# Second buffer for the score tiles, with the per-slab schedule of the scalar and tensor engines rearranged

A Trainium2 kernel in raw Bass, reviewed for correctness before it was run.

## The reference

~~~python
import numpy as np
import jax
import jax.numpy as jnp
def _softmax(x, axis=-1):
    return jax.nn.softmax(x, axis=axis)
def _gelu(x):
    return jax.nn.gelu(x, approximate=True)
def _silu(x):
    return jax.nn.silu(x)
def _sigmoid(x):
    return jax.nn.sigmoid(x)
def _layernorm(x, axis=-1, eps=1e-05):
    m = jnp.mean(x, axis=axis, keepdims=True)
    v = jnp.var(x, axis=axis, keepdims=True)
    return (x - m) / jnp.sqrt(v + eps)
def _scatter_add(tgt, idx, src, axis=0):
    return tgt.at[idx].add(src)
def _segment_sum(src, seg, n):
    return jax.ops.segment_sum(src, seg, n)
kernel_name = 'mk_seq_postln_d1_jaxref_r8_af33ec'
def setup_inputs(seed: int=0):
    np.random.seed(seed)
    _w = jnp.asarray
    def _L0_attn_setup():
        import jax, jax.numpy as jnp
        import numpy as np
        B, S, D = (4, 512, 128)
        key = jax.random.key(seed)
        ks = jax.random.split(key, 7)
        scale = 1.0 / np.sqrt(D)
        return {'x': jax.random.normal(ks[0], (B, S, D), dtype=jnp.float32), 'W_in': jax.random.normal(ks[1], (D, D), dtype=jnp.float32) * scale, 'W_select': jax.random.normal(ks[2], (D, D), dtype=jnp.float32) * scale, 'W_gate': jax.random.normal(ks[3], (D, D), dtype=jnp.float32) * scale, 'W_out': jax.random.normal(ks[4], (D, D), dtype=jnp.float32) * scale, 'W_delta': jax.random.normal(ks[5], (D, D), dtype=jnp.float32) * scale, 'log_a': jax.random.normal(ks[6], (D,), dtype=jnp.float32) * 0.1}
    _L0_attn_in = _L0_attn_setup()
    def _L0_ffn_setup():
        import jax, jax.numpy as jnp
        import numpy as np
        TOPK = 8
        BN_EPS = 1e-05
        key = jax.random.key(seed)
        ks = jax.random.split(key, 5)
        b, n, d = (2, 128, 128)
        h, nk, kd = (8, 32, 128)
        ne = nk * nk
        scale = 0.02
        return {'inputs': jax.random.normal(ks[0], (b, n, d), jnp.float32), 'gamma': jnp.ones((d,), jnp.float32), 'beta': jnp.zeros((d,), jnp.float32), 'w_q': jax.random.normal(ks[1], (2 * h * kd, d), jnp.float32) * scale, 'keys': jax.random.normal(ks[2], (h, nk, 2, kd), jnp.float32) * scale, 'key_in': jax.random.normal(ks[3], (ne, d), jnp.float32) * scale, 'key_out': jax.random.normal(ks[4], (ne, d), jnp.float32) * scale}
    _L0_ffn_in = _L0_ffn_setup()
    _d = {'L0_attn_x': _L0_attn_in['x'], 'L0_attn_W_in': _L0_attn_in['W_in'], 'L0_attn_W_select': _L0_attn_in['W_select'], 'L0_attn_W_gate': _L0_attn_in['W_gate'], 'L0_attn_W_out': _L0_attn_in['W_out'], 'L0_attn_W_delta': _L0_attn_in['W_delta'], 'L0_attn_log_a': _L0_attn_in['log_a'], 'L0_ffn_gamma': _L0_ffn_in['gamma'], 'L0_ffn_beta': _L0_ffn_in['beta'], 'L0_ffn_w_q': _L0_ffn_in['w_q'], 'L0_ffn_keys': _L0_ffn_in['keys'], 'L0_ffn_key_in': _L0_ffn_in['key_in'], 'L0_ffn_key_out': _L0_ffn_in['key_out']}
    _x0 = _d['L0_attn_x']
    _d['L0_attn_x'] = jax.random.normal(jax.random.fold_in(jax.random.key(seed), 1), (4, 1024, 128), dtype=_x0.dtype)
    del _x0
    return _d
def reference(L0_attn_x, L0_attn_W_in, L0_attn_W_select, L0_attn_W_gate, L0_attn_W_out, L0_attn_W_delta, L0_attn_log_a, L0_ffn_gamma, L0_ffn_beta, L0_ffn_w_q, L0_ffn_keys, L0_ffn_key_in, L0_ffn_key_out):
    def _L0_attn_ref(x, W_in, W_select, W_gate, W_out, W_delta, log_a):
        import jax, jax.numpy as jnp
        import numpy as np
        B, S, D = (4, 512, 128)
        a_base = jax.nn.sigmoid(log_a).astype(x.dtype)
        delta = jnp.maximum(jax.nn.softplus(jnp.einsum('bsd,ed->bse', x, W_delta)), 0.0001)
        decay = jnp.exp(-delta * a_base)
        update = jax.nn.sigmoid(jnp.einsum('bsd,ed->bse', x, W_select)) * jnp.tanh(jnp.einsum('bsd,ed->bse', x, W_in))
        gate = jax.nn.sigmoid(jnp.einsum('bsd,ed->bse', x, W_gate))
        def step(state, inputs):
            dec_t, upd_t = inputs
            state = dec_t * state + upd_t
            return (state, state)
        init = jnp.zeros((x.shape[0], x.shape[2]), dtype=x.dtype)
        _, states = jax.lax.scan(step, init, (decay.transpose(1, 0, 2), update.transpose(1, 0, 2)))
        states = states.transpose(1, 0, 2)
        out = gate * states
        y = jnp.einsum('bsd,ed->bse', out, W_out)
        return y
    def _L0_ffn_ref(inputs, gamma, beta, w_q, keys, key_in, key_out):
        import jax, jax.numpy as jnp
        import numpy as np
        TOPK = 8
        BN_EPS = 1e-05
        b, n, d = inputs.shape
        h, nk, _, kd = keys.shape
        k = TOPK
        x = inputs.reshape(b * n, d)
        mu = jnp.mean(x, axis=0)
        var = jnp.mean(jnp.square(x - mu), axis=0)
        xn = (x - mu) * jax.lax.rsqrt(var + BN_EPS) * gamma + beta
        q = (xn @ w_q.T).reshape(b, n, 2, h, kd).transpose(2, 0, 1, 3, 4)
        sim = jnp.einsum('pbnhd,hkpd->pbnhk', q, keys)
        s, i = jax.lax.top_k(sim, k)
        sx, sy = (s[0], s[1])
        ix, iy = (i[0], i[1])
        all_scores = (sx[..., :, None] + sy[..., None, :]).reshape(b, n, h, k * k)
        all_idx = (ix[..., :, None] * nk + iy[..., None, :]).reshape(b, n, h, k * k)
        scores, pk = jax.lax.top_k(all_scores, k)
        idx = jnp.take_along_axis(all_idx, pk, axis=-1)
        w_down = key_in[idx]
        w_up = key_out[idx]
        o = jnp.einsum('bnd,bnhkd->bnhk', inputs, w_down)
        o = jax.nn.gelu(o, approximate=False) * jax.nn.softmax(scores, axis=-1)
        return jnp.einsum('bnhk,bnhkd->bnd', o, w_up)
    x = L0_attn_x
    x = _layernorm(x + _L0_attn_ref(x, L0_attn_W_in, L0_attn_W_select, L0_attn_W_gate, L0_attn_W_out, L0_attn_W_delta, L0_attn_log_a), axis=-1)
    x = _layernorm(x + _L0_ffn_ref(x, L0_ffn_gamma, L0_ffn_beta, L0_ffn_w_q, L0_ffn_keys, L0_ffn_key_in, L0_ffn_key_out), axis=-1)
    return x
_drawn_inputs = setup_inputs
def setup_inputs(seed=0):
    import zlib
    import numpy as np
    out = dict(_drawn_inputs(seed))
    spreads = {'L0_ffn_gamma': (1.0, 0.6), 'L0_ffn_beta': (0.0, 0.8)}
    factors = {'L0_attn_log_a': 7.388,
     'L0_ffn_w_q': 8.0,
     'L0_ffn_keys': 8.0,
     'L0_ffn_key_in': 8.0,
     'L0_ffn_key_out': 8.0}
    for name, (base, spread) in spreads.items():
        noise = np.random.default_rng([zlib.crc32(name.encode()), seed]).standard_normal(out[name].shape)
        drawn = base * np.exp(spread * noise) if base else spread * noise
        out[name] = jnp.asarray(drawn.astype(out[name].dtype))
    for name, factor in factors.items():
        out[name] = (out[name] * factor).astype(out[name].dtype)
    return out
~~~

## The kernel before

This version passed the check below.

Parts that the change does not touch are left out, as marked.

~~~python
from contextlib import ExitStack
import concourse.bass as bass
from concourse import mybir
ALU = mybir.AluOpType
ACT = mybir.ActivationFunctionType
AX_X = mybir.AxisListType.X
F32 = mybir.dt.float32
F16 = mybir.dt.float16
U16 = mybir.dt.uint16
U32 = mybir.dt.uint32
I32 = mybir.dt.int32
P = 128
LN_EPS = 1e-5
BN_EPS = 1e-5
W_SCALE = 2.0 ** 14
RANK = 4096.0
CODE_BASE = 128
def seqffn_kernel(nc, x, w_in, w_select, w_gate, w_out, w_delta, log_a, gamma, beta, w_q, keys,
                  key_in, key_out, out):
    B, S, D = x.shape
    H, NK, _, KD = keys.shape
    NE = NK * NK
    TOPK = 8
    T = B * S // P
    CH = 4
    CW = CH * P
    NCH = T // CH
    GR = 4
    NG = NCH // GR
    ROW_CH = S // CW
    ROWS = 2 * H
    RH = 2 * H
    NCAND = 20
    SL = H * TOPK
    NS = T // 2
    SW = 2 * P
    NI, NJ = 64, 16
    JR = NJ // 2
    assert D == P and KD == P and NK == 32 and H == 8 and NE == NI * NJ and GR % ROW_CH == 0
    x_v = x.rearrange("b (n p e) d -> p (b n) e d", p=P, e=2)
    out_v = out.rearrange("b (n p e) d -> p (b n) e d", p=P, e=2)
    with ExitStack() as ctx:
        def sb(name, shape, dt=F32):
            return ctx.enter_context(nc.sbuf_tensor(name, shape, dt))
        def sem(name):
            return ctx.enter_context(nc.semaphore(name))
        psum = ctx.enter_context(nc.psum_tensor("psum", [P, 8 * 512], F32))
        def bank(i):
            return psum[:, i * 512:(i + 1) * 512]
        ident = sb("ident", [P, P])
        ident16 = sb("ident16", [P, P], F16)
        iota_i = sb("iota_i", [P, NI + NJ, 2], I32)
        iota = sb("iota", [P, NI + NJ, 2], F16)
        eps = sb("eps", [P, 1])
        cols = sb("cols", [P, 3])
        a_base = sb("a_base", [P, 1])
        neg_a = sb("neg_a", [P, 1])
        nat = sb("nat", [P, 17, P])
        trn = sb("trn", [P, 17, P])
        ko = sb("ko", [P, NJ, P])
        msim = sb("msim", [P, ROWS * NK])
        wq = sb("wq", [P, ROWS, P])
        arena = sb("arena", [P, 24576])
        xT, absd, ex1, lnd, relu, sp, decay, tin, sel, gate, states, outg = (
            arena[:, i * GR * CW:(i + 1) * GR * CW].rearrange("p (k w) -> p k w", k=GR) for i in range(12))
        st1 = sb("st1", [P, T, 6])
        mv1 = sb("mv1", [P, T, 2])
        rstd1 = sb("rstd1", [P, T])
        x1 = sb("x1", [P, T, P])
        x1T = sb("x1T", [P, T * P])
        bst = sb("bst", [P, NCH, 6])
        bmv = sb("bmv", [P, 2])
        bsd = sb("bsd", [P, 1])
        bsc = sb("bsc", [P, 2])
        xn = sb("xn", [P, 2, P])
        sims = sb("sims", [P, 2, ROWS, NK])
        vals = sb("vals", [P, 2, RH, TOPK])
        idx = sb("idx", [P, 2, RH, TOPK], U32)
        ixf = sb("ixf", [P, RH, TOPK])
        iyf = sb("iyf", [P, RH, TOPK])
        cand = sb("cand", [P, RH, NCAND])
        code = sb("code", [P, RH, NCAND])
        top = sb("top", [P, RH, TOPK])
        dif = sb("dif", [P, RH, NCAND])
        ex = sb("ex", [P, RH * NCAND])
        above = sb("above", [P, RH, NCAND])
        sgn = sb("sgn", [P, RH * NCAND])
        words = sb("words", [P, 2, RH, NCAND])
        picked = sb("picked", [P, 2, RH, TOPK])
        exk = sb("exk", [P, RH, TOPK])
        zsum = sb("zsum", [P, RH])
        zinv = sb("zinv", [P, RH])
        wk = sb("wk", [P, RH, TOPK])
        codes = sb("codes", [P, 2, 2 * SL], U16)
        lists = sb("lists", [P, 4, 2 * SL], F16)
        listsT = sb("listsT", [P, 4, P], F16)
        XW, YW = P * NI // 2, P * NJ // 2
        hots = arena[:, 0:XW + 3 * YW].bitcast(F16)
        hotx = hots[:, 0:2 * XW].rearrange("p (g i s) -> p g i s", i=NI, s=2)
        hoty = hots[:, 2 * XW:2 * XW + 2 * YW].rearrange("p (g j s) -> p g j s", j=NJ, s=2)
        hotw = hots[:, 2 * XW + 2 * YW:].rearrange("p (w g j s) -> p w g j s", w=2, j=NJ, s=2)
        AW = NJ * P
        at_pn = XW + 3 * YW
        pn = arena[:, at_pn:at_pn + 2 * AW].rearrange("p (u j w) -> p u j w", u=2, j=NJ)
        at_gl = at_pn + 2 * AW
        gl = arena[:, at_gl:at_gl + 4 * AW].rearrange("p (u j w) -> p u j w", u=4, j=NJ)
        zf = nat[:, 0:CH, :]
        st2 = sb("st2", [P, CH, 6])
        mv2 = sb("mv2", [P, CH, 2])
        rstd2 = sb("rstd2", [P, CH])
        nmr2 = sb("nmr2", [P, CH])
        outb = nat[:, CH:2 * CH, :]
        words16 = words[:, :, :, :].rearrange("p w h c -> p w (h c)").bitcast(U16).rearrange(
            "p w (c s) -> p w c s", s=2)
        picked16 = picked[:, :, :, :].rearrange("p w h k -> p w (h k)").bitcast(U16).rearrange(
            "p w (k s) -> p w k s", s=2)
        ex16 = ex[:, :].bitcast(U16).rearrange("p (c s) -> p s c", s=2)
        exk16 = exk[:, :, :].rearrange("p h k -> p (h k)").bitcast(U16).rearrange(
            "p (k s) -> p s k", s=2)
        b_xT, b_delta, b_in, b_sel, b_gate = bank(0), (bank(1), bank(2)), bank(3), bank(4), bank(5)
        b_y1 = (bank(6), bank(7))
        b_w, b_m = (bank(7), bank(6), bank(0), bank(1), bank(2)), bank(0)
        b_x1T = tuple(bank(1 + i) for i in range(GR))
        b_sim, b_p, b_g = (bank(0), bank(1)), 2, (bank(4), bank(5))
        b_lists = bank(7)[:, 0:256].bitcast(F16)
        y2 = psum[:, 6 * 512:8 * 512].rearrange("p (e w) -> p e w", e=2)[:, :, 256:512].rearrange(
            "p e (m d) -> p e m d", m=2)
        names = """iota_done ld_w ld_wout ld_keys ld_rest ld_x0 ld_x1 ld_x2 ld_x3 ld_x4 ld_x5 ld_x6 ld_x7 c_ident c_iota
# ... lines 129 to 131 left out
            nrm x1T_mm x1T_evac bst_done bmv_done bsd_done bsd_inv bsc_half bsc_mu bsc_done
            xn_done sim_mm sims_ready vals_done idx_done ixf_done cand_done top_done dif_done ex_done
            lo_done code_done dt_done sgn_done hi_done picked_done exk_done codes_done z_done zinv_done
            wk_done whi_done wlo_done conv_done lists_mm lists_evac hoty_done hot_done
            p_mm p_evac g_mm gelu_done a_done a_tail y2_mm zf_done st2_done mv2_done sd2 rstd2_done nmr2_done
            out_done stored""".split()
        s = {n: sem(n) for n in names}
        W_GROUPS = ((0, 4), (4, 5), (5, 9), (9, 13), (13, 17))
# ... lines 140 to 147 left out
        def _(sp_eng):
            for c in range(NCH):
                sp_eng.dma_start(x1[:, c * CH:(c + 1) * CH, :].rearrange("p (m e) d -> p m e d", e=2),
                                 x_v[:, 2 * c:2 * c + 2]).then_inc(s[f"ld_x{c}"], 16)
# ... lines 152 to 163 left out
            sp_eng.dma_start(wq[:, :, :], w_q.rearrange("(r k) d -> k r d", k=P)).then_inc(s["ld_keys"], 16)
            for q in range(NCH):
                wait(sp_eng, "out_done", q + 1)
                sp_eng.dma_start(out_v[:, 2 * q:2 * q + 2],
                                 outb.rearrange("p (m e) d -> p m e d", e=2)).then_inc(s["stored"], 16)
            sp_eng.wait_ge(s["stored"], 16 * NCH)
        @block.gpsimd
        def _(pool):
# ... lines 172 to 198 left out
            def candidate_sums(m):
                wait(pool, "vals_done", m * 2 + 2)
                wait(pool, "top_done", m)
                wait(pool, "dt_done", m)
                vx, vy = vals[:, 0], vals[:, 1]
                pool.tensor_tensor(cand[:, :, 0:8], vx[:, :, 0:1].to_broadcast([P, RH, 8]), vy, ALU.add)
                pool.tensor_tensor(cand[:, :, 8:12], vx[:, :, 1:2].to_broadcast([P, RH, 4]), vy[:, :, 0:4], ALU.add)
# ... lines 206 to 214 left out
            def candidate_codes(m):
                wait(pool, "idx_done", m * 2 + 2)
                pool.tensor_copy(iyf[:, :, :], idx[:, 1])
                pool.tensor_scalar(ixf[:, :, :], idx[:, 0], float(CODE_BASE), float(NK), ALU.add, ALU.mult).then_inc(
                    s["ixf_done"], 1)
                wait(pool, "ixf_done", m + 1)
# ... lines 221 to 241 left out
            def weigh(m):
                wait(pool, "p_evac", m * 2 + 2)
                wait(pool, "gelu_done", (m // 2 + 1) * JR)
                for r in range(4):
                    js = slice(4 * r, 4 * r + 4)
                    pool.tensor_tensor(gl[:, m % 4, js], pn[:, m % 2, js], gl[:, m % 4, js],
                                       ALU.mult).then_inc(s["a_done"], 1)
            for m in range(NS + 1):
                if m < NS:
                    candidate_sums(m)
                if m >= 1:
                    halves(m - 1)
                if m >= 2:
                    weigh(m - 2)
                if m < NS:
                    candidate_codes(m)
                    over_eighth(m)
        @block.scalar
        def _(act):
# ... lines 261 to 264 left out
            def weights_out(g):
                lo, hi = W_GROUPS[g]
                act.wait_ge(s["w_trn"], g + 1)
                act.activation(trn[:, lo:hi, :], b_w[g][:, 0:(hi - lo) * P], ACT.Copy).then_inc(s["w_evac"], 1)
            weights_out(0)
            act.wait_ge(s["ld_rest"], 48)
# ... lines 271 to 283 left out
                    wait(act, "ln_done", c + 1 - GR)
                    act.activation(ex1[:, k], absd[:, k], ACT.Exp, scale=-1.0).then_inc(s["e_done"], 1)
                for k in range(GR):
                    c = g * GR + k
                    wait(act, "e_done", c + 1)
                    wait(act, "sp_raw", c + 1 - GR)
                    act.activation(lnd[:, k], ex1[:, k], ACT.Ln, bias=1.0).then_inc(s["ln_done"], 1)
                if g == 0:
                    weights_out(1)
                for k in range(GR):
                    c = g * GR + k
                    wait(act, "z_sel", c + 1)
                    wait(act, "upd_done", c + 1 - GR)
                    act.activation(sel[:, k], b_sel, ACT.Sigmoid).then_inc(s["sel_done"], 1)
                    wait(act, "z_gate", c + 1)
                    wait(act, "gated", c + 1 - GR)
                    act.activation(gate[:, k], b_gate, ACT.Sigmoid).then_inc(s["gate_done"], 1)
                for k in range(GR):
                    c = g * GR + k
                    wait(act, "sp_done", c + 1)
                    wait(act, "scan_done", c + 1 - GR)
                    act.activation(decay[:, k], sp[:, k], ACT.Exp, scale=neg_a[:, 0:1]).then_inc(s["decay_done"], 1)
            act.wait_ge(s["c_nega"], 1)
            for g in range(NG):
                group(g)
            for g in range(2, 5):
                weights_out(g)
            act.wait_ge(s["mv1_done"], 6)
            act.wait_ge(s["c_misc"], 1)
            act.activation(rstd1[:, :], mv1[:, :, 1], ACT.Sqrt, bias=eps[:, 0:1]).then_inc(s["sd1"], 1)
            act.wait_ge(s["m_mm"], 1)
            act.activation(msim[:, :], b_m, ACT.Copy).then_inc(s["m_evac"], 1)
            for c in range(NCH):
                wait(act, "x1T_mm", c + 1)
                act.activation(x1T[:, c * CW:(c + 1) * CW], b_x1T[c % GR], ACT.Copy).then_inc(s["x1T_evac"], 1)
            act.wait_ge(s["bmv_done"], 1)
            act.activation(bsd[:, :], bmv[:, 1:2], ACT.Sqrt, bias=eps[:, 0:1]).then_inc(s["bsd_done"], 1)
            act.wait_ge(s["bsc_done"], 1)
            act.wait_ge(s["x1T_evac"], NCH)
            def normed(m):
                wait(act, "sim_mm", m * 2)
                act.activation(xn[:, :, :].rearrange("d t (g e) -> d t g e", e=2),
                               x1T[:, m * SW:(m + 1) * SW].rearrange("d (e t g) -> d t g e", e=2, t=2),
                               ACT.Identity, bias=bsc[:, 1:2], scale=bsc[:, 0:1]).then_inc(s["xn_done"], 1)
            def sims_out(m):
                for t in range(2):
                    wait(act, "sim_mm", m * 2 + (t + 1))
                    wait(act, "idx_done", m * 2 - 1 + t)
                    act.activation(sims[:, t].rearrange("p r k -> p (r k)"), b_sim[t], ACT.Copy).then_inc(
                        s["sims_ready"], 1)
            def exps(m):
                wait(act, "dif_done", m + 1)
                wait(act, "lo_done", m)
                act.activation(ex[:, :], dif[:, :, :].rearrange("p h c -> p (h c)"), ACT.Exp).then_inc(s["ex_done"], 1)
            def low_halves(m):
                wait(act, "ex_done", m + 1)
                wait(act, "picked_done", m)
                act.activation(words16[:, :, :, 0], ex16, ACT.Copy).then_inc(s["lo_done"], 1)
            def signs(m):
                wait(act, "dt_done", m + 1)
                wait(act, "hi_done", m)
                act.activation(sgn[:, :], above[:, :, :].rearrange("p h c -> p (h c)"), ACT.Sign).then_inc(s["sgn_done"], 1)
            def convert(m):
                wait(act, "codes_done", m + 1)
                wait(act, "lists_mm", m)
                act.activation(lists[:, 0:2, :], codes[:, :, :], ACT.Copy).then_inc(s["conv_done"], 1)
            def lists_out(m):
                wait(act, "lists_mm", m + 1)
                wait(act, "hot_done", m * 2)
                act.activation(listsT[:, :, :].rearrange("p f t -> p (f t)"), b_lists, ACT.Copy).then_inc(s["lists_evac"], 1)
            def p_out(m, hf):
                wait(act, "p_mm", m * 2 + hf + 1)
                if hf == 0:
                    wait(act, "a_done", (m - 1) * 4)
                src = psum[:, b_p * 512:(b_p + 2) * 512].rearrange("p (t g j) -> p j t g", t=2, j=NJ)
                dst = pn[:, m % 2].rearrange("p j (t g) -> p j t g", t=2)[:, :, :, 32 * hf:32 * hf + 32]
                act.activation(dst, src, ACT.Copy, scale=1.0 / W_SCALE).then_inc(s["p_evac"], 1)
            def gelus(q):
                wait(act, "y2_mm", q * 2 - 2)
                for r in range(JR):
                    wait(act, "g_mm", q * JR + (r + 1))
                    act.activation(gl[:, (2 * q) % 4:(2 * q) % 4 + 2, 2 * r:2 * r + 2, :].rearrange("p m j w -> p j m w"),
                                   b_g[r % 2].rearrange("p (j m w) -> p j m w", j=2, m=2), ACT.Gelu).then_inc(
                                       s["gelu_done"], 1)
            def spread2(q):
                wait(act, "mv2_done", q + 1)
                wait(act, "nmr2_done", q)
                wait(act, "out_done", q)
                act.activation(rstd2[:, :], mv2[:, :, 1], ACT.Sqrt, bias=eps[:, 0:1]).then_inc(s["sd2"], 1)
            def norm_out(q):
                wait(act, "nmr2_done", q + 1)
                wait(act, "stored", q * 16)
                for t in range(CH):
                    end = act.activation(outb[:, t, :], zf[:, t, :], ACT.Identity, bias=nmr2[:, t:t + 1],
                                         scale=rstd2[:, t:t + 1])
                end.then_inc(s["out_done"], 1)
            normed(0)
            sims_out(0)
            normed(1)
            for m in range(NS + 1):
                if m >= 1:
                    signs(m - 1)
                if m >= 2:
                    p_out(m - 2, 1)
                if 2 <= m + 1 < NS:
                    normed(m + 1)
                if m < NS:
                    exps(m)
                if m >= 1:
                    convert(m - 1)
                if m < NS:
                    low_halves(m)
                if m >= 1:
                    lists_out(m - 1)
                if m % 2 and m < NS:
                    gelus(m // 2)
                if m + 1 < NS:
                    sims_out(m + 1)
                if m >= 4 and m % 2 == 0:
                    spread2(m // 2 - 2)
                    norm_out(m // 2 - 2)
                if m >= 1:
                    p_out(m - 1, 0)
            p_out(NS - 1, 1)
            spread2(NCH - 1)
            norm_out(NCH - 1)
        @block.vector
        def _(dve):
            dve.wait_ge(s["c_iota"], 1)
            dve.tensor_copy(iota[:, :, :], iota_i[:, :, :]).then_inc(s["iota_done"], 1)
            def evac_x(g, k):
                c = g * GR + k
                wait(dve, "xT_mm", c + 1)
                wait(dve, "z_gate", c + 1 - GR)
                dve.tensor_copy(by_parity(xT[:, k]), b_xT.rearrange("d (m e p) -> d m e p", m=2, e=2)).then_inc(
                    s["xT_evac"], 1)
            def positive_part(g, k):
                c = g * GR + k
                wait(dve, "abs_done", c + 1)
                wait(dve, "sp_raw", c + 1 - GR)
                dve.tensor_scalar(relu[:, k], b_delta[k % 2], 0.0, None, ALU.max).then_inc(s["relu_done"], 1)
            def softplus(g, k):
                c = g * GR + k
                wait(dve, "ln_done", c + 1)
                wait(dve, "relu_done", c + 1)
                wait(dve, "decay_done", c + 1 - GR)
                dve.tensor_tensor(sp[:, k], relu[:, k], lnd[:, k], ALU.add).then_inc(s["sp_raw"], 1)
                wait(dve, "sp_raw", c + 1)
                dve.tensor_scalar(sp[:, k], sp[:, k], 1e-4, None, ALU.max).then_inc(s["sp_done"], 1)
            def scan(g, k):
                c = g * GR + k
                wait(dve, "upd_done", c + 1)
                wait(dve, "decay_done", c + 1)
                wait(dve, "gated", c + 1 - GR)
                wait(dve, "scan_done", c)
                dve.tensor_tensor_scan(states[:, k], decay[:, k], tin[:, k],
                                       0.0 if k % ROW_CH == 0 else states[:, k - 1, CW - 1:CW],
                                       ALU.mult, ALU.add).then_inc(s["scan_done"], 1)
            def add_y(g, k):
                c = g * GR + k
                wait(dve, "y1_mm", c + 1)
                mine = x1[:, c * CH:(c + 1) * CH, :]
                dve.tensor_tensor(mine, b_y1[k % 2].rearrange("p (t d) -> p t d", t=CH), mine, ALU.add).then_inc(s["x1_sum"], 1)
                wait(dve, "x1_sum", c + 1)
                for t in range(CH):
                    dve.bn_stats(st1[:, c * CH + t, :], x1[:, c * CH + t, :]).then_inc(s["st1_done"], 1)
            evac_x(0, 0)
            for g in range(NG):
                for k in range(GR):
                    if k + 1 < GR:
                        evac_x(g, k + 1)
# ... lines 455 to 464 left out
            for k in range(GR):
                scan(NG - 1, k)
            for k in range(GR):
                add_y(NG - 1, k)
            dve.wait_ge(s["st1_done"], T)
            dve.tensor_tensor(mv1[:, :, 0], st1[:, :, 1], st1[:, :, 4], ALU.add).then_inc(s["mv1_done"], 1)
            dve.tensor_tensor(mv1[:, :, 1], st1[:, :, 1], st1[:, :, 4], ALU.subtract).then_inc(s["mv1_done"], 1)
            dve.tensor_tensor(rstd1[:, :], st1[:, :, 2], st1[:, :, 5], ALU.add).then_inc(s["mv1_done"], 1)
            dve.wait_ge(s["mv1_done"], 3)
            dve.tensor_scalar(mv1[:, :, 0], mv1[:, :, 0], 0.5, None, ALU.mult).then_inc(s["mv1_done"], 1)
            dve.scalar_tensor_tensor(out=mv1[:, :, 1], in0=mv1[:, :, 1], scalar=0.25, in1=mv1[:, :, 1],
                                     op0=ALU.mult, op1=ALU.mult).then_inc(s["mv1_done"], 1)
            dve.wait_ge(s["mv1_done"], 5)
            dve.scalar_tensor_tensor(out=mv1[:, :, 1], in0=rstd1[:, :], scalar=1.0 / D, in1=mv1[:, :, 1],
                                     op0=ALU.mult, op1=ALU.add).then_inc(s["mv1_done"], 1)
            dve.wait_ge(s["sd1"], 1)
            dve.reciprocal(rstd1[:, :], rstd1[:, :]).then_inc(s["rstd1_done"], 1)
            dve.wait_ge(s["rstd1_done"], 1)
            def norm_x1(c):
                for n in range(c * CH, (c + 1) * CH):
                    end = dve.tensor_scalar(x1[:, n, :], x1[:, n, :], mv1[:, n:n + 1, 0], rstd1[:, n:n + 1],
                                            ALU.subtract, ALU.mult)
                end.then_inc(s["nrm"], 1)
            def batch_stats(c):
                wait(dve, "x1T_evac", c + 1)
                dve.bn_stats(bst[:, c, :], b_x1T[c % GR]).then_inc(s["bst_done"], 1)
            for c in range(NCH):
                norm_x1(c)
                if c >= 2:
                    batch_stats(c - 2)
            batch_stats(NCH - 2)
            batch_stats(NCH - 1)
            dve.wait_ge(s["bst_done"], NCH)
            dve.bn_aggr(bmv[:, :], bst[:, :, :]).then_inc(s["bmv_done"], 1)
            dve.wait_ge(s["bsd_done"], 1)
            dve.reciprocal(bsd[:, :], bsd[:, :]).then_inc(s["bsd_inv"], 1)
            dve.wait_ge(s["bsd_inv"], 1)
            dve.tensor_tensor(bsc[:, 0:1], bsd[:, :], cols[:, 1:2], ALU.mult).then_inc(s["bsc_half"], 1)
            dve.wait_ge(s["bsc_half"], 1)
            dve.tensor_tensor(bsd[:, :], bsc[:, 0:1], bmv[:, 0:1], ALU.mult).then_inc(s["bsc_mu"], 1)
            dve.wait_ge(s["bsc_mu"], 1)
            dve.tensor_tensor(bsc[:, 1:2], cols[:, 2:3], bsd[:, :], ALU.subtract).then_inc(s["bsc_done"], 1)
            def greatest(m):
                for t in range(2):
                    wait(dve, "sims_ready", m * 2 + (t + 1))
                    for r in range(ROWS):
                        p, h = r // H, r % H
                        end = dve.max(vals[:, p, t * H + h, :], sims[:, t, r, :])
                    end.then_inc(s["vals_done"], 1)
            def indices(m):
                for t in range(2):
                    wait(dve, "vals_done", m * 2 + (t + 1))
                    for r in range(ROWS):
                        p, h = r // H, r % H
                        end = dve.max_index(idx[:, p, t * H + h, :], vals[:, p, t * H + h, :], sims[:, t, r, :])
                    end.then_inc(s["idx_done"], 1)
            def top_sums(m):
                wait(dve, "cand_done", m + 1)
                for r in range(RH):
                    end = dve.max(top[:, r, :], cand[:, r, :])
                end.then_inc(s["top_done"], 1)
            def pack(m):
                wait(dve, "code_done", m + 1)
                wait(dve, "sgn_done", m + 1)
                wait(dve, "picked_done", m)
                dve.scalar_tensor_tensor(
                    out=words16[:, :, :, 1],
                    in0=sgn[:, :].unsqueeze(1).to_broadcast([P, 2, RH * NCAND]), scalar=RANK,
                    in1=code[:, :, :].rearrange("p h c -> p (h c)").unsqueeze(1).to_broadcast([P, 2, RH * NCAND]),
                    op0=ALU.mult, op1=ALU.add).then_inc(s["hi_done"], 1)
            def pick(m):
                wait(dve, "lo_done", m + 1)
                wait(dve, "hi_done", m + 1)
                for w in range(2):
                    for r in range(RH):
                        end = dve.max(picked[:, w, r, :], words[:, w, r, :])
                end.then_inc(s["picked_done"], 1)
            def weights_and_codes(m):
                wait(dve, "conv_done", m)
                wait(dve, "picked_done", m + 1)
                dve.tensor_copy(exk16, picked16[:, :, :, 0]).then_inc(s["exk_done"], 1)
                dve.tensor_scalar(codes[:, 0, :], picked16[:, 0, :, 1], NE - NJ, None, ALU.bitwise_and)
                wait(dve, "exk_done", m + 1)
                dve.reduce_sum(zsum[:, :], exk[:, :, :], AX_X).then_inc(s["z_done"], 1)
                dve.tensor_scalar(codes[:, 1, :], picked16[:, 0, :, 1], NJ - 1, None,
                                  ALU.bitwise_and).then_inc(s["codes_done"], 1)
                wait(dve, "z_done", m + 1)
                dve.reciprocal(zinv[:, :], zsum[:, :]).then_inc(s["zinv_done"], 1)
                wait(dve, "zinv_done", m + 1)
                wait(dve, "wlo_done", m)
                dve.scalar_tensor_tensor(out=wk[:, :, :], in0=exk[:, :, :], scalar=W_SCALE,
                                         in1=zinv[:, :].unsqueeze(2).to_broadcast([P, RH, TOPK]), op0=ALU.mult,
                                         op1=ALU.mult).then_inc(s["wk_done"], 1)
            def hots_of(m, hf):
                at = slice(32 * hf, 32 * hf + 32)
                def spread(f, n):
                    v = listsT[:, f, 64 * hf:64 * hf + 64].rearrange("p (g s) -> p g s", s=2)
                    return v.unsqueeze(2).to_broadcast([P, 32, n, 2])
                wait(dve, "lists_evac", m + 1)
                dve.tensor_tensor(hoty[:, at], iota[:, NI:].unsqueeze(1).to_broadcast([P, 32, NJ, 2]),
                                  spread(1, NJ), ALU.is_equal).then_inc(s["hoty_done"], 1)
                wait(dve, "p_mm", m * 2 - 1 + hf)
# ... lines 567 to 585 left out
            def scales(q):
# ... lines 587 to 589 left out
                dve.scalar_tensor_tensor(out=nmr2[:, :], in0=mv2[:, :, 0], scalar=-1.0, in1=rstd2[:, :],
                                         op0=ALU.mult, op1=ALU.mult).then_inc(s["nmr2_done"], 1)
            for m in range(NS + 1):
                if m < NS:
                    greatest(m)
                if m >= 1:
                    pack(m - 1)
                    pick(m - 1)
                    weights_and_codes(m - 1)
                if m < NS:
                    indices(m)
                    top_sums(m)
                if m >= 1:
                    hots_of(m - 1, 0)
                    if m >= 4 and m % 2 == 0:
                        residual(m // 2 - 2)
                    hots_of(m - 1, 1)
                    if m >= 4 and m % 2 == 0:
                        scales(m // 2 - 2)
            dve.wait_ge(s["gelu_done"], NCH * JR)
            for hf in range(2):
                dve.wait_ge(s["p_evac"], (NS - 1) * 2 + hf + 1)
                at = slice(32 * hf, 32 * hf + 32)
                a = gl[:, (NS - 1) % 4].rearrange("p j (t g) -> p j t g", t=2)[:, :, :, at]
                dve.tensor_tensor(a, pn[:, (NS - 1) % 2].rearrange("p j (t g) -> p j t g", t=2)[:, :, :, at], a,
                                  ALU.mult).then_inc(s["a_tail"], 1)
            residual(NCH - 1)
            scales(NCH - 1)
        @block.tensor
        def _(pe):
# ... lines 620 to 671 left out
            pe.wait_ge(s["ld_keys"], 16 * 7)
            pe.wait_ge(s["relu_done"], NCH)
            for g in range(2, 5):
                weights(g)
            for k in range(GR):
                project_out(NG - 1, k)
            pe.wait_ge(s["w_evac"], 5)
            for r in range(ROWS):
                p, h = r // H, r % H
                end = pe.matmul(b_m[:, r * NK:(r + 1) * NK], wq[:, r, :],
                                trn[:, 5 + 2 * (h // 4) + p, (h % 4) * NK:(h % 4 + 1) * NK], start=True, stop=True)
            end.then_inc(s["m_mm"], 1)
            for c in range(NCH):
                wait(pe, "nrm", c + 1)
                wait(pe, "bst_done", c + 1 - GR)
# ... lines 687 to 689 left out
            pe.wait_ge(s["m_evac"], 1)
            pe.wait_ge(s["x1T_evac"], NCH)
            def scores(m):
                wait(pe, "xn_done", m + 1)
                for t in range(2):
                    wait(pe, "sims_ready", m * 2 - 1 + t)
                    pe.matmul(b_sim[t], xn[:, t], msim[:, :], start=True, stop=True).then_inc(s["sim_mm"], 1)
            def lists_turned(m):
                wait(pe, "conv_done", m + 1)
                wait(pe, "wlo_done", m + 1)
                wait(pe, "lists_evac", m)
                for f in range(4):
                    end = pe.transpose(b_lists[:, f * P:(f + 1) * P], lists[:, f, :], ident16[:, :])
                end.then_inc(s["lists_mm"], 1)
            def scatter(m, hf):
                wait(pe, "p_evac", m * 2 + hf)
                wait(pe, "hot_done", m * 2 + (hf + 1))
                for k in range(32):
                    g = 32 * hf + k
                    for e in range(2):
                        for tile in range(2):
                            rows = slice(64 * tile, 64 * tile + 64)
                            at = (b_p + tile) * 512 + NJ * k
                            for part in range(2):
                                end = pe.matmul(psum[64 * e:64 * e + 64, at:at + NJ], hotx[rows, g, :, e],
                                                hotw[rows, part, g, :, e], start=(part == 0), stop=(part == 1))
                end.then_inc(s["p_mm"], 1)
            def experts_in(q):
                tokens = x1T[:, q * CW:(q + 1) * CW].rearrange("d (m e p) -> d e m p", m=2, e=2)
                for r in range(JR):
                    wait(pe, "gelu_done", q * JR + r - 1)
                    for b in range(2):
                        for e in range(2):
                            end = pe.matmul(b_g[r % 2][64 * e:64 * e + 64, b * SW:(b + 1) * SW],
                                            trn[:, 9 + r, 64 * b:64 * b + 64], tokens[:, e], start=True, stop=True)
                    end.then_inc(s["g_mm"], 1)
            def experts_out(m):
                wait(pe, "zf_done", m // 2)
                for j in range(NJ):
                    if m < NS - 1:
                        wait(pe, "a_done", m * 4 + j // 4 + 1)
                    else:
                        pe.wait_ge(s["a_tail"], 2)
                    for e in range(2):
                        rows = slice(64 * e, 64 * e + 64)
                        end = pe.matmul(y2[:, e, m % 2], gl[rows, m % 4, j, :], ko[rows, j, :], start=(j == 0),
                                        stop=(j == NJ - 1))
                end.then_inc(s["y2_mm"], 1)
            scores(0)
            scores(1)
            for m in range(NS + 1):
                if m >= 3:
                    wait(pe, "lists_evac", m - 1)
                    experts_out(m - 3)
                if m >= 1:
                    lists_turned(m - 1)
                if 2 <= m + 1 < NS:
                    scores(m + 1)
                if m % 2 and m < NS:
                    experts_in(m // 2)
                if m >= 1:
                    scatter(m - 1, 0)
                    scatter(m - 1, 1)
            wait(pe, "lists_evac", NS)
            experts_out(NS - 2)
            experts_out(NS - 1)
_INS = ['L0_attn_x', 'L0_attn_W_in', 'L0_attn_W_select', 'L0_attn_W_gate', 'L0_attn_W_out', 'L0_attn_W_delta',
        'L0_attn_log_a', 'L0_ffn_gamma', 'L0_ffn_beta', 'L0_ffn_w_q', 'L0_ffn_keys', 'L0_ffn_key_in',
        'L0_ffn_key_out']
def kernel(**inputs):
    import numpy as _np
    import concourse.bacc as _bacc
    from concourse import mybir as _mybir
    from concourse.bass_utils import run_bass_kernel_spmd as _run
    nc = _bacc.Bacc("TRN2", target_bir_lowering=False, num_devices=1)
    arrays, args = {}, []
    for name in _INS:
        a = _np.ascontiguousarray(inputs[name])
        arrays[f"in_{name}_dram"] = a
        args.append(nc.dram_tensor(f"in_{name}_dram", a.shape, _mybir.dt.from_np(a.dtype), kind="ExternalInput").ap())
    shape = inputs['L0_attn_x'].shape
    args.append(nc.dram_tensor("out_0_dram", shape, _mybir.dt.float32, kind="ExternalOutput").ap())
    seqffn_kernel(nc, *args)
    r = _run(nc, [arrays], core_ids=[0])
    return r.results[0]["out_0_dram"]
~~~

## The change

The change lets score extraction run a slab ahead. `sims` becomes double-buffered by slab parity, so the evacuation of slab m+1 need only wait for the index search of slab m-1. The tensor engine issues `scores(m + 1)` at the head of each trip. The scalar engine evacuates those scores before the gelus, computes `signs(m)` in its own trip, and delays `norm_out` to the next odd trip. At the end, `experts_out(NS - 2)` moves ahead of the last scatter so that the tail is shorter.

~~~diff
--- before.py
+++ after.py
@@ -72,9 +72,9 @@
         bmv = sb("bmv", [P, 2])
         bsd = sb("bsd", [P, 1])
         bsc = sb("bsc", [P, 2])
         xn = sb("xn", [P, 2, P])
-        sims = sb("sims", [P, 2, ROWS, NK])
+        sims = sb("sims", [P, 2, 2, ROWS, NK])
         vals = sb("vals", [P, 2, RH, TOPK])
         idx = sb("idx", [P, 2, RH, TOPK], U32)
         ixf = sb("ixf", [P, RH, TOPK])
         iyf = sb("iyf", [P, RH, TOPK])
@@ -327,10 +327,10 @@
                                ACT.Identity, bias=bsc[:, 1:2], scale=bsc[:, 0:1]).then_inc(s["xn_done"], 1)
             def sims_out(m):
                 for t in range(2):
                     wait(act, "sim_mm", m * 2 + (t + 1))
-                    wait(act, "idx_done", m * 2 - 1 + t)
-                    act.activation(sims[:, t].rearrange("p r k -> p (r k)"), b_sim[t], ACT.Copy).then_inc(
+                    wait(act, "idx_done", m * 2 - 3 + t)
+                    act.activation(sims[:, m % 2, t].rearrange("p r k -> p (r k)"), b_sim[t], ACT.Copy).then_inc(
                         s["sims_ready"], 1)
             def exps(m):
                 wait(act, "dif_done", m + 1)
                 wait(act, "lo_done", m)
@@ -380,10 +380,10 @@
             normed(0)
             sims_out(0)
             normed(1)
             for m in range(NS + 1):
-                if m >= 1:
-                    signs(m - 1)
+                if m >= 5 and m % 2:
+                    norm_out(m // 2 - 2)
                 if m >= 2:
                     p_out(m - 2, 1)
                 if 2 <= m + 1 < NS:
                     normed(m + 1)
@@ -394,17 +394,19 @@
                 if m < NS:
                     low_halves(m)
                 if m >= 1:
                     lists_out(m - 1)
+                if m + 1 < NS:
+                    sims_out(m + 1)
                 if m % 2 and m < NS:
                     gelus(m // 2)
-                if m + 1 < NS:
-                    sims_out(m + 1)
                 if m >= 4 and m % 2 == 0:
                     spread2(m // 2 - 2)
-                    norm_out(m // 2 - 2)
+                if m < NS:
+                    signs(m)
                 if m >= 1:
                     p_out(m - 1, 0)
+            norm_out(NCH - 2)
             p_out(NS - 1, 1)
             spread2(NCH - 1)
             norm_out(NCH - 1)
         @block.vector
@@ -508,16 +510,16 @@
                 for t in range(2):
                     wait(dve, "sims_ready", m * 2 + (t + 1))
                     for r in range(ROWS):
                         p, h = r // H, r % H
-                        end = dve.max(vals[:, p, t * H + h, :], sims[:, t, r, :])
+                        end = dve.max(vals[:, p, t * H + h, :], sims[:, m % 2, t, r, :])
                     end.then_inc(s["vals_done"], 1)
             def indices(m):
                 for t in range(2):
                     wait(dve, "vals_done", m * 2 + (t + 1))
                     for r in range(ROWS):
                         p, h = r // H, r % H
-                        end = dve.max_index(idx[:, p, t * H + h, :], vals[:, p, t * H + h, :], sims[:, t, r, :])
+                        end = dve.max_index(idx[:, p, t * H + h, :], vals[:, p, t * H + h, :], sims[:, m % 2, t, r, :])
                     end.then_inc(s["idx_done"], 1)
             def top_sums(m):
                 wait(dve, "cand_done", m + 1)
                 for r in range(RH):
@@ -735,24 +737,24 @@
                         end = pe.matmul(y2[:, e, m % 2], gl[rows, m % 4, j, :], ko[rows, j, :], start=(j == 0),
                                         stop=(j == NJ - 1))
                 end.then_inc(s["y2_mm"], 1)
             scores(0)
-            scores(1)
             for m in range(NS + 1):
+                if m + 1 < NS:
+                    scores(m + 1)
                 if m >= 3:
                     wait(pe, "lists_evac", m - 1)
                     experts_out(m - 3)
                 if m >= 1:
                     lists_turned(m - 1)
-                if 2 <= m + 1 < NS:
-                    scores(m + 1)
                 if m % 2 and m < NS:
                     experts_in(m // 2)
+                if m == NS:
+                    wait(pe, "lists_evac", NS)
+                    experts_out(NS - 2)
                 if m >= 1:
                     scatter(m - 1, 0)
                     scatter(m - 1, 1)
-            wait(pe, "lists_evac", NS)
-            experts_out(NS - 2)
             experts_out(NS - 1)
 _INS = ['L0_attn_x', 'L0_attn_W_in', 'L0_attn_W_select', 'L0_attn_W_gate', 'L0_attn_W_out', 'L0_attn_W_delta',
         'L0_attn_log_a', 'L0_ffn_gamma', 'L0_ffn_beta', 'L0_ffn_w_q', 'L0_ffn_keys', 'L0_ffn_key_in',
         'L0_ffn_key_out']
~~~

## The check

The check is the build for the chip, then a run in the instruction-level simulator with its race detector on. The run must end, and the outputs must be finite and agree with the reference within bounds. The ways it can end:

A. it passes
B. a data race: two accesses to the same memory (SBUF, PSUM or DRAM) that nothing orders, a PSUM bank conflict among them
C. a semaphore race: a wait that different increments can meet, or an increment or clear that is not ordered with a wait and can change what the wait sees
D. deadlock or hang: instructions wait on each other for ever, whether the build finds the cycle, the simulator stops, or the run times out
E. NaN or inf turns up in an output or on the way
F. wrong values: finite, but they differ from the reference by more than the check allows
G. a read of memory that was never written or still holds another tile's data, or an access out of bounds
H. the build refuses the kernel: no space, an operand or instruction that the hardware rules do not allow, or a check of the builder such as low-precision accumulation
I. the chip stops the program with an error

## The review, before the run

Sizes: T=32, NCH=8, NS=16. The main loops run m=0..16.

**`sims` reuse.** `sims_out(j)` writes slot j%2 after `wait(act, "idx_done", j * 2 - 3 + t)`.
- `indices(j-2)` half t raises `idx_done` to 2(j-2)+t+1 = 2j-3+t, which is exactly the last reader of that slot.
- For j=0 and 1 the value is at most 0. The old code already passed -1 and 0 here.
- `greatest` and `indices` both use `m % 2`, and `sims_ready` is still 2m+t+1.

**`vals`, still single.** This deserves the least trust. Formerly `sims_ready` for slab m directly implied `idx_done` for slab m-1. So `greatest(m)` could not overwrite `vals` under `indices(m-1)`. That direct link is gone, but a longer one remains:
- Pool's `candidate_codes(m-1)` waits `idx_done` 2m, and `over_eighth(m-1)` follows it in Pool order.
- `exps(m-1)` waits `dif_done` m and precedes `sims_out(m)` in ACT trip m-1.
- `greatest(m)` waits on that `sims_ready`.

Pool's reads of `vals` are covered by `top_sums(m-1)` waiting `cand_done` m.

**`signs`.** It runs for m=0..15, still 16 times. It waits `dt_done` m+1 and `hi_done` m. The latter comes from `pack(m-1)` in DVE trip m, which needs `sgn_done` m from ACT trip m-1. There is no cycle. `above` cannot be rewritten early, because `halves` needs the weights that follow `pack`, and `pack` waits on `sgn_done`.

**`norm_out`.** Odd trips 5..15 give q=0..5; q=6 and q=7 follow the loop.
- `spread2(q)` runs at trip 2q+4 and waits `out_done` q, raised by `norm_out(q-1)` at trip 2q+3. This protects `rstd2`, and through `sd2` also `nmr2`.
- `residual(q+1)` rewrites `zf` only after `hots_of(2q+5, 0)` has seen `lists_evac` 2q+6, which is later in ACT order than `norm_out(q)`.
- `residual(7)` follows `p_evac` 32, and `norm_out(6)` stands before `p_out(15, 1)`.
- `outb` is guarded by `stored`.

**PE head of trip.** `scores(m+1)` needs `xn_done` m+2 and `sims_ready` 2m+1+t.
- The second comes from ACT trip m-1.
- Before `normed(m+1)`, ACT trip m runs only `norm_out` and `p_out(m-2, 1)`. These need DVE trip m-1 and `scatter(m-2, 1)` from PE trip m-1, so no wait points forward.
- `normed(m+1)` waits `sim_mm` 2m+2, so `xn` is free.

**`gelus` after `sims_out`.** `experts_in` comes after `scores(m+1)` on PE, matching the new ACT order. `gl` and banks 4 and 5 keep their explicit `y2_mm`, `g_mm` and `gelu_done` waits.

**Trip 16.** PE runs `experts_out(13)`, `lists_turned(15)`, `experts_out(14)`, then the scatters.
- `experts_out(14)` needs `zf_done` 7 from `residual(6)`. That needs `lists_evac` 16 and `y2_mm` 14, both available without `scatter(15)`.
- It also needs `a_done` 57 to 60 from `weigh(14)`. That needs `p_evac` 30 (head of ACT trip 16) and `gelu_done` 64 (trip 15).

**Bank 7, shared by lists and `y2`.** `wait(pe, "lists_evac", NS)` still precedes `experts_out(14)`, and `zf_done` orders PE against the DVE read. `lists_turned(m)` needs codes that DVE produces after the earlier `residual`. Banks 0 and 1 are guarded by `sims_ready`, and banks 2 and 3 by `p_evac` and `p_mm`. Accumulation groups in one bank remain sequential.

**Space.** `sims` grows from 4 KiB to 8 KiB per partition. All tensors sum to about 198,200 bytes. The Trainium skill's SBUF page gives about 208 KiB (212,992 bytes) usable on trn2, so it fits.

**Numerics, shapes, initialisation.** The arithmetic is unchanged. `sims[:, m % 2, t]` has the old shape, and each slot is written before its first read. Semaphore producers are unchanged, each still in program order.

The residual doubt lies in waits inside the omitted Pool and residual lines.

A 88%, B 5%, C 1%, D 3%, E 0.5%, F 1%, G 0.5%, H 1%, I 0%.

Forecast: A

## The result

The version failed with a data race.

~~~text
RaceCondition: Single-core race (core 0)
WRITE(vals) without proper synchronization with prior op READ(vals) which is DVE instruction #166, but this WRITE is only synchronized with DVE instructions through #165.
Prior Instruction I-1787 : DVE MaxIndex wait:S[vals_done]>=1 out=[dt.uint32@idx_set:[[256, 128], [1, 8]]] in=[dt.float32@vals_set:[[256, 128], [1, 8]], dt.float32@sims_set:[[2048, 128], [1, 32]]] 
Current Instruction I-1838 : DVE Max wait:S[sims_ready]>=3 out=[dt.float32@vals_set:[[256, 128], [1, 8]]] in=[dt.float32@sims_set+1024:[[2048, 128], [1, 32]]] 
~~~

## The repair

A later version passed the same check. Against the failing version:

~~~diff
--- before.py
+++ after.py
@@ -503,18 +503,19 @@
             dve.wait_ge(s["bsd_inv"], 1)
             dve.tensor_tensor(bsc[:, 0:1], bsd[:, :], cols[:, 1:2], ALU.mult).then_inc(s["bsc_half"], 1)
             dve.wait_ge(s["bsc_half"], 1)
             dve.tensor_tensor(bsd[:, :], bsc[:, 0:1], bmv[:, 0:1], ALU.mult).then_inc(s["bsc_mu"], 1)
             dve.wait_ge(s["bsc_mu"], 1)
             dve.tensor_tensor(bsc[:, 1:2], cols[:, 2:3], bsd[:, :], ALU.subtract).then_inc(s["bsc_done"], 1)
             def greatest(m):
                 for t in range(2):
                     wait(dve, "sims_ready", m * 2 + (t + 1))
+                    wait(dve, "idx_done", m * 2 - 1 + t)
                     for r in range(ROWS):
                         p, h = r // H, r % H
                         end = dve.max(vals[:, p, t * H + h, :], sims[:, m % 2, t, r, :])
                     end.then_inc(s["vals_done"], 1)
             def indices(m):
                 for t in range(2):
                     wait(dve, "vals_done", m * 2 + (t + 1))
                     for r in range(ROWS):
                         p, h = r // H, r % H
~~~

## Why

**The fault.** `greatest(m)` rewrites `vals`, and no wait in the printed lines orders that write after `indices(m-1)`, which reads it; the message shows the race for slab 1. `vals` has no slot per slab. In the failing version the only wait inside `greatest` is `wait(dve, "sims_ready", m * 2 + (t + 1))`.

**How the order was lost.** Before the change, `sims_out(m)` held `wait(act, "idx_done", m * 2 - 1 + t)`. That value is 2(m-1)+t+1, the increment made when half t of `indices(m-1)` ends. So `sims_ready` for slab m also told DVE that half t of the previous index search was over.

One wait therefore protected both `sims` and `vals`. With two slots for `sims`, the change relaxed it to `wait(act, "idx_done", m * 2 - 3 + t)`. That is right for `sims`, but `vals` stayed single and lost its guard. For slab 1, half 0, the value falls from 1 to -1.

**Matching the message.** The current instruction waits `S[sims_ready]>=3` and reads `sims_set+1024`. Slot 1 begins at 2·16·32 = 1024 elements, so this is the first Max of `greatest(1)`, half 0. The prior instruction, waiting `S[vals_done]>=1`, is the first MaxIndex of `indices(0)`.

The DVE count agrees:
- iota: 1.
- First phase, taking eight chunks and nothing else in the lines left out: 8 + 8 + 16 + 8 + 40 = 80.
- `mv1` work and its reciprocal: 7.
- `norm_x1`: 32. `batch_stats`: 8.
- `bn_aggr` to `bsc`: 5.
- Total: 133. The 32 Max of `greatest(0)` bring it to 165.

So #165 is the last Max of `greatest(0)`, and #166 is the first MaxIndex of `indices(0)`. The write is known to follow `vals_done` 2 and nothing later. DVE's own wait for `vals_done` 2, in the second half of `indices(0)`, is enough for that bound. Pool's `wait(pool, "vals_done", m * 2 + 2)` in `candidate_sums(0)` would give the same bound if an increment after it reaches `greatest(1)`.

No path carried `idx_done`. One that did, through the wait for 2 in `candidate_codes(0)`, would have reached #197, the last of the 32 MaxIndex. One through `top_done` 1 would have reached #213.

DVE program order does place `indices(0)` before `greatest(1)`. The detector does not accept that order alone, and the programming rules say same-engine waits are often required.

**The repair.** It adds one line to `greatest`: `wait(dve, "idx_done", m * 2 - 1 + t)`. This is the old value, moved from the producer of `sims` to the writer of `vals`. For m=1 it asks for 1 and 2; for m=15, for 29 and 30. Those increments stand earlier in DVE order, so the wait cannot deadlock.

It is a real ordering of write after read, so it cures the fault under the checked rules. ACT keeps the looser wait and can still evacuate scores early. The second `sims` slot, the moved `signs` and `norm_out`, and the new tensor order are all outside the repair diff. They were part of the version that passed.

**Not settled.** The line that raises `dif_done` is left out. The message suggests that it does not follow the `idx_done` wait of `candidate_codes`. Another reading is that the detector gives Pool's program order no credit there. The message names one pair only; the printed lines show no direct wait for slabs 2 to 15 either, but no report on those is shown.

## On a chip

Harm is doubtful, and none is shown. The Trainium skill's PSUM page calls the VectorE queue strict FIFO, and by the code 47 DVE instructions stand between the reported MaxIndex and the Max that overwrites its input. The stale-data cases that the skill measured between VectorE instructions are reads after writes, so this write after read is not among them, and the checker's objection is all that the evidence shows.

## The review in hindsight

The review picked the right buffer. It called `vals` the place that "deserves the least trust" and said correctly that the direct link from `sims_ready` to `idx_done` was gone. It gave B 5% all the same.

What went wrong is the use of "`exps(m-1)` waits `dif_done` m and precedes `sims_out(m)`", true in itself, as the end of a chain through `candidate_codes(m-1)` and `over_eighth(m-1)`. That chain holds only if `dif_done` is raised after Pool's wait on `idx_done`. The line that raises it is left out, and missing it is no blame. Treating its position as known was the error.

The printed code gave reason to doubt. `candidate_sums` fills `cand[:, :, 0:8]` from the top of each sorted list, so the largest sum is at hand there. A difference from it needs neither `top_done` nor `idx_done`. By its name, `over_eighth` fits `above` and `dt_done` better than `dif`.

Within the printed lines, `greatest` waits only on `sims_ready`, and the diff weakens the one printed wait that carried `idx_done` into it. The closed suspicion should have stayed open, with B given far more weight.

The check of `sims`, "exactly the last reader of that slot", was sound.

## What to carry to other kernels

When a buffer gets a second slot and a wait is loosened to match, list every other buffer that the old wait protected through a chain. For each one that stays single, check what still orders its writer after its last reader; here a wait at the writer with the old count restored that order. Two instructions on one engine can still need a semaphore between a read and a later overwrite to satisfy this race detector, even many instructions apart. A replacement chain counts as proof only if the line raising each of its semaphores has been read.
